# Attention phase: the value-projection matmuls, the splitting of the normalised head output and the block-sum copy are rescheduled across the Tensor, Scalar, Vector and GpSimd streams

A Trainium2 kernel in raw Bass, reviewed for correctness before it was run.

## The reference

~~~python
import numpy as np
import jax
import jax.numpy as jnp
def _softmax(x, axis=-1):
    return jax.nn.softmax(x, axis=axis)
def _gelu(x):
    return jax.nn.gelu(x, approximate=True)
def _silu(x):
    return jax.nn.silu(x)
def _sigmoid(x):
    return jax.nn.sigmoid(x)
def _layernorm(x, axis=-1, eps=1e-05):
    m = jnp.mean(x, axis=axis, keepdims=True)
    v = jnp.var(x, axis=axis, keepdims=True)
    return (x - m) / jnp.sqrt(v + eps)
def _scatter_add(tgt, idx, src, axis=0):
    return tgt.at[idx].add(src)
def _segment_sum(src, seg, n):
    return jax.ops.segment_sum(src, seg, n)
kernel_name = 'mk_seq_preln_d1_jaxref_r8_e99c20'
def setup_inputs(seed: int=0):
    np.random.seed(seed)
    _w = jnp.asarray
    def _L0_attn_setup():
        import jax, jax.numpy as jnp
        import numpy as np
        B, S, H = (1, 256, 512)
        NH = 32
        Q_LORA, KV_LORA = (192, 64)
        QK_NOPE, QK_ROPE = (128, 64)
        Q_HEAD = QK_NOPE + QK_ROPE
        V_HEAD = 128
        key = jax.random.key(seed)
        ks = jax.random.split(key, 12)
        def lin(k, out_d, in_d):
            s = 1.0 / np.sqrt(in_d)
            return jax.random.uniform(k, (out_d, in_d), jnp.float32, -s, s)
        return {'hidden_size': jax.random.normal(ks[0], (B, S, H), jnp.float32), 'Wq_c': lin(ks[1], Q_LORA, H), 'bq_c': jnp.zeros((Q_LORA,), jnp.float32), 'Wq_up': lin(ks[2], NH * Q_HEAD, Q_LORA), 'bq_up': jnp.zeros((NH * Q_HEAD,), jnp.float32), 'Wkv_c': lin(ks[3], KV_LORA + QK_ROPE, H), 'bkv_c': jnp.zeros((KV_LORA + QK_ROPE,), jnp.float32), 'Wkv_up': lin(ks[4], NH * (QK_NOPE + V_HEAD), KV_LORA), 'bkv_up': jnp.zeros((NH * (QK_NOPE + V_HEAD),), jnp.float32), 'Wo': lin(ks[5], H, V_HEAD), 'bo': jnp.zeros((H,), jnp.float32)}
    _L0_attn_in = _L0_attn_setup()
    def _L0_ffn_setup():
        import jax, jax.numpy as jnp
        import numpy as np
        import math
        D = 512
        TOKENS = (4, 256)
        P = 0.8
        def conn_dense(kernel, x):
            w = jnp.where(kernel, jnp.asarray(1.0, x.dtype), jnp.asarray(-1.0, x.dtype))
            return x @ w
        def ei_dense(x, kernel, scale, p):
            in_dim = x.shape[-1]
            ne = round(in_dim * p)
            x_exc = x[..., :ne]
            x_inh = x[..., ne:]
            xx = jnp.concatenate([x_exc, -p / (1.0 - p) * x_inh], axis=-1)
            return scale * conn_dense(kernel, xx)
        key = jax.random.key(seed)
        ks = jax.random.split(key, 4)
        x = jax.random.normal(ks[0], (*TOKENS, D), dtype=jnp.float32)
        k0 = jax.random.bernoulli(ks[1], 0.5, (D, D))
        k1 = jax.random.bernoulli(ks[2], 0.5, (D, D))
        k2 = jax.random.bernoulli(ks[3], 0.5, (D, D))
        s = jnp.asarray(1.0 / math.sqrt(D), dtype=jnp.float32)
        return {'x': x, 'k0': k0, 's0': s, 'k1': k1, 's1': s, 'k2': k2, 's2': s}
    _L0_ffn_in = _L0_ffn_setup()
    _d = {'L0_attn_hidden_size': _L0_attn_in['hidden_size'], 'L0_attn_Wq_c': _L0_attn_in['Wq_c'], 'L0_attn_bq_c': _L0_attn_in['bq_c'], 'L0_attn_Wq_up': _L0_attn_in['Wq_up'], 'L0_attn_bq_up': _L0_attn_in['bq_up'], 'L0_attn_Wkv_c': _L0_attn_in['Wkv_c'], 'L0_attn_bkv_c': _L0_attn_in['bkv_c'], 'L0_attn_Wkv_up': _L0_attn_in['Wkv_up'], 'L0_attn_bkv_up': _L0_attn_in['bkv_up'], 'L0_attn_Wo': _L0_attn_in['Wo'], 'L0_attn_bo': _L0_attn_in['bo'], 'L0_ffn_k0': _L0_ffn_in['k0'], 'L0_ffn_s0': _L0_ffn_in['s0'], 'L0_ffn_k1': _L0_ffn_in['k1'], 'L0_ffn_s1': _L0_ffn_in['s1'], 'L0_ffn_k2': _L0_ffn_in['k2'], 'L0_ffn_s2': _L0_ffn_in['s2']}
    _x0 = _d['L0_attn_hidden_size']
    _d['L0_attn_hidden_size'] = jax.random.normal(jax.random.fold_in(jax.random.key(seed), 1), (2, 1024, 512), dtype=_x0.dtype)
    del _x0
    return _d
def reference(L0_attn_hidden_size, L0_attn_Wq_c, L0_attn_bq_c, L0_attn_Wq_up, L0_attn_bq_up, L0_attn_Wkv_c, L0_attn_bkv_c, L0_attn_Wkv_up, L0_attn_bkv_up, L0_attn_Wo, L0_attn_bo, L0_ffn_k0, L0_ffn_s0, L0_ffn_k1, L0_ffn_s1, L0_ffn_k2, L0_ffn_s2):
    def _L0_attn_ref(hidden_size, Wq_c, bq_c, Wq_up, bq_up, Wkv_c, bkv_c, Wkv_up, bkv_up, Wo, bo):
        import jax, jax.numpy as jnp
        import numpy as np
        B, S, H = (1, 256, 512)
        NH = 32
        Q_LORA, KV_LORA = (192, 64)
        QK_NOPE, QK_ROPE = (128, 64)
        Q_HEAD = QK_NOPE + QK_ROPE
        V_HEAD = 128
        b, s, _ = hidden_size.shape
        q_c = hidden_size @ Wq_c.T + bq_c
        q = (q_c @ Wq_up.T + bq_up).reshape(b, s, NH, Q_HEAD).transpose(0, 2, 1, 3)
        kv = hidden_size @ Wkv_c.T + bkv_c
        kv_nope, kv_rope = (kv[..., :KV_LORA], kv[..., KV_LORA:])
        kvu = (kv_nope @ Wkv_up.T + bkv_up).reshape(b, s, NH, QK_NOPE + V_HEAD).transpose(0, 2, 1, 3)
        k_nope, v = (kvu[..., :QK_NOPE], kvu[..., QK_NOPE:])
        k_rope = jnp.broadcast_to(kv_rope[:, None, :, :], (b, NH, s, QK_ROPE))
        k = jnp.concatenate([k_nope, k_rope], axis=-1)
        scores = jnp.einsum('bhqd,bhkd->bhqk', q, k) / np.sqrt(Q_HEAD)
        attn = jax.nn.softmax(scores, axis=-1)
        o = jnp.einsum('bhqk,bhkv->bhqv', attn, v)
        out = jnp.einsum('bhsv,Hv->bsH', o, Wo) + bo
        return out
    def _L0_ffn_ref(x, k0, s0, k1, s1, k2, s2):
        import jax, jax.numpy as jnp
        import numpy as np
        import math
        D = 512
        TOKENS = (4, 256)
        P = 0.8
        def conn_dense(kernel, x):
            w = jnp.where(kernel, jnp.asarray(1.0, x.dtype), jnp.asarray(-1.0, x.dtype))
            return x @ w
        def ei_dense(x, kernel, scale, p):
            in_dim = x.shape[-1]
            ne = round(in_dim * p)
            x_exc = x[..., :ne]
            x_inh = x[..., ne:]
            xx = jnp.concatenate([x_exc, -p / (1.0 - p) * x_inh], axis=-1)
            return scale * conn_dense(kernel, xx)
        h = s0 * conn_dense(k0, x)
        h = jax.nn.relu(h) * 2.0
        h = ei_dense(h, k1, s1, P)
        h = jax.nn.relu(h) * 2.0
        return ei_dense(h, k2, s2, P)
    x = L0_attn_hidden_size
    x = x + _L0_attn_ref(_layernorm(x, axis=-1), L0_attn_Wq_c, L0_attn_bq_c, L0_attn_Wq_up, L0_attn_bq_up, L0_attn_Wkv_c, L0_attn_bkv_c, L0_attn_Wkv_up, L0_attn_bkv_up, L0_attn_Wo, L0_attn_bo)
    x = x + _L0_ffn_ref(_layernorm(x, axis=-1), L0_ffn_k0, L0_ffn_s0, L0_ffn_k1, L0_ffn_s1, L0_ffn_k2, L0_ffn_s2)
    return x
_drawn_inputs = setup_inputs
def setup_inputs(seed=0):
    import zlib
    import numpy as np
    out = dict(_drawn_inputs(seed))
    spreads = {'L0_attn_bq_c': (0.0, 0.8),
     'L0_attn_bq_up': (0.0, 0.8),
     'L0_attn_bkv_c': (0.0, 0.1),
     'L0_attn_bkv_up': (0.0, 0.1),
     'L0_attn_bo': (0.0, 0.1)}
    factors = {'L0_attn_Wq_c': 3.935, 'L0_attn_Wq_up': 3.698}
    for name, (base, spread) in spreads.items():
        noise = np.random.default_rng([zlib.crc32(name.encode()), seed]).standard_normal(out[name].shape)
        drawn = base * np.exp(spread * noise) if base else spread * noise
        out[name] = jnp.asarray(drawn.astype(out[name].dtype))
    for name, factor in factors.items():
        out[name] = (out[name] * factor).astype(out[name].dtype)
    return out
~~~

## The kernel before

This version passed the check below.

Parts that the change does not touch are left out, as marked.

~~~python
from contextlib import ExitStack
import numpy as np
import concourse.bass as bass
from concourse import mybir
F32 = mybir.dt.float32
F32R = mybir.dt.float32r
U8 = mybir.dt.uint8
ACT = mybir.ActivationFunctionType
ALU = mybir.AluOpType
AX = mybir.AxisListType
ds = bass.ds
P = 128
NH = 32
NOPE, ROPE, VH = 128, 64, 128
QHEAD = NOPE + ROPE
QL, KVL = 192, 64
QB = QL - P
HID = 512
KT = HID // P
BATCH, SEQ = 2, 1024
TOK = BATCH * SEQ
TT = TOK // P
BLK = 512
NB = TOK // BLK
UN = BLK // P
KEYT = SEQ // P
NG = NB * NH
EPS = 1e-5
SCALE = float(1.0 / np.sqrt(QHEAD))
EXC = round(HID * 0.8)
INH = float(np.float32(-0.8 / (1.0 - 0.8)))
R_WK, R_BK, R_BQ, R_QR, R_N = 256, 320, 321, 322, 450
HG = 4
def f32(ap):
    return ap.bitcast(F32)
def prepare(nc, dram, keep):
    with ExitStack() as ctx:
        sb = lambda n, s, d=F32: ctx.enter_context(nc.sbuf_tensor(n, s, d))
        ps = lambda n: ctx.enter_context(nc.psum_tensor(n, [P, 512], F32))
        sem = lambda n: ctx.enter_context(nc.semaphore(n))
# ... lines 41 to 68 left out
        W = 66
# ... lines 70 to 74 left out
        @block.gpsimd
        def _(pool):
            for free in (emptied, xnT_ready, proj_out, c_out, split_done, xn_used, *split_out):
                pool.sem_inc(free, 1)
            nc.gpsimd.memset(ident[:], 0.0).then_inc(const, 1)
            nc.gpsimd.memset(ones[:], 1.0).then_inc(const, 1)
            nc.gpsimd.memset(eps[:], EPS).then_inc(const, 1)
            pool.wait_ge(const, 3)
            nc.gpsimd.affine_select(out=ident[:], in_=ident[:], compare_op=ALU.not_equal, fill=1.0, base=0,
                                    pattern=[[-1, P]], channel_multiplier=1).then_inc(const, 1)
        @block.sync
        def _(sp):
# ... lines 87 to 94 left out
            for n in range(NB):
                sp.dma_start(x_all[:, UN * n:UN * (n + 1), :],
                             dram["x"][n * BLK:(n + 1) * BLK, :].rearrange("(t p) d -> p t d", p=P)).then_inc(x_in[n], 16)
            sp.dma_start(wqc[:], dram["wqcT"].rearrange("(k p) c -> p k c", p=P)).then_inc(w_in, 16)
            sp.dma_start(wkvc[:], dram["wkvcT"].rearrange("(k p) c -> p k c", p=P)).then_inc(w_in, 16)
# ... lines 100 to 111 left out
        def _(pe):
# ... lines 113 to 135 left out
            with pe.Fori(0, NB) as n:
# ... lines 137 to 143 left out
                for u in range(UN):
                    tok = slice(u * P, (u + 1) * P)
                    out = psD[:, u * NH:(u + 1) * NH]
                    mm(out, qaf[:, tok], wcA[:], start=True, stop=False)
                    mm(out, qbf[0:QB, tok], wcB[0:QB, :], start=False, stop=False)
                    last = mm(out, ones[:], bqk[:], start=False, stop=True)
                last.then_inc(c_done, 1)
                for u in range(UN):
                    tok = slice(u * P, (u + 1) * P)
                    last = nc.tensor.transpose(psN[:, u * KVL:(u + 1) * KVL], kvf[0:KVL, tok], ident[0:KVL, 0:KVL])
                last.then_inc(n_done, 1)
        @block.scalar
        def _(act):
            with act.Fori(0, groups // 2) as g2:
                for i in range(2):
                    act.wait_ge(absorbed, 2 * g2 + i + 1)
                    act.wait_ge(split_done, 2 * g2 + i + 1)
                    heads = ds((2 * g2 + i) * HG, HG)
                    nc.scalar.activation(full[:, :, 0, 0:KVL], vA[:, :, 0:KVL], ACT.Copy, scale=SCALE)
                    nc.scalar.activation(full[:, :, 1, 0:KVL], vB[:, :, 0:KVL], ACT.Copy, scale=SCALE)
                    nc.scalar.activation(wcA[:, heads], vA[:, :, KVL], ACT.Copy, scale=SCALE)
                    nc.scalar.activation(wcB[:, heads], vB[:, :, KVL], ACT.Copy, scale=SCALE)
                    nc.scalar.activation(keep["beff"][0:KVL, heads], vC[0:KVL, :, 1], ACT.Copy,
                                         scale=SCALE).then_inc(emptied, 1)
            act.wait_ge(step, TT * 2)
            act.wait_ge(const, 3)
            nc.scalar.activation(std[:], mv[:, :, 1], ACT.Sqrt, bias=eps[:]).then_inc(std_done, 1)
            with act.Fori(0, TT // 2) as t2:
                for i in range(2):
                    act.wait_ge(xn_used, 2 * t2 + i + 2)
                    nc.scalar.activation(xnT[:, :, ds((2 * t2 + i) * P, P)],
                                         psT[i][:].rearrange("p (k c) -> p k c", k=KT), ACT.Copy).then_inc(xnT_ready, 1)
            act.wait_ge(w_in, 48)
            with act.Fori(0, NB) as n:
# ... lines 178 to 182 left out
        def _(dve):
# ... lines 184 to 190 left out
            dve.wait_ge(bias_in, 16)
            link(v.tensor_scalar(keep["beff"][KVL:P, :], bqr[KVL:P, :], SCALE, None, ALU.mult))
            per = 4
            with dve.Fori(0, groups // 2) as g2:
                for i in range(2):
# ... lines 196 to 200 left out
                    v.scalar_tensor_tensor(out=bqk[:, heads], in0=raw[i][:, :, R_BK], scalar=SCALE,
                                           in1=raw[i][:, :, R_BQ], op0=ALU.mult, op1=ALU.mult)
                    v.tensor_scalar(full[:, :, :, KVL:P], raw[i][:, :, R_QR:R_N].rearrange("p h (s c) -> p h s c", s=2),
                                    SCALE, None, ALU.mult).then_inc(done, 1)
                    dve.wait_ge(emptied, g + 2)
                    dve.wait_ge(done, base + 1)
                    v.tensor_copy(high[:], full[:]).then_inc(done, 1)
                    dve.wait_ge(split_out[i], 16 * g2 + 1)
                    v.tensor_copy(split[i][:, :, 0, :], full[:, :, 0, :]).then_inc(done, 1)
                    v.tensor_copy(split[i][0:QB, :, 2, :], full[0:QB, :, 1, :]).then_inc(done, 1)
                    dve.wait_ge(done, base + 4)
                    v.tensor_tensor(split[i][:, :, 1, :], full[:, :, 0, :], f32(high[:, :, 0, :]), ALU.subtract)
                    v.tensor_tensor(split[i][QB:P, :, 2, :], full[QB:P, :, 1, :], f32(high[QB:P, :, 1, :]),
                                    ALU.subtract).then_inc(split_done, 1)
            for t in range(TT):
# ... lines 216 to 231 left out
            with dve.Fori(0, NB) as n:
                tok = ds(n * BLK, BLK)
                for j, (src, rows, hi, lo) in enumerate(((kvf, P, "kvTH", "kvTL"), (qaf, P, "qaH", "qaL"), (qbf, QB, "qbH", "qbL"))):
                    dve.wait_ge(proj_out, 3 * n + j + 2)
# ... lines 236 to 238 left out
                dve.wait_ge(c_done, n + 1)
                v.tensor_copy(keep["c_all"][:, ds(n * NH * UN, NH * UN)].rearrange("p (h u) -> p u h", h=NH),
                              psD[:, 0:UN * NH].rearrange("p (u h) -> p u h", u=UN)).then_inc(c_out, 1)
                dve.wait_ge(n_done, n + 1)
                four = psN[:, 0:UN * KVL].rearrange("p (u c) -> p u c", u=UN)
                v.tensor_copy(keep["kvn"][:, ds(UN * n, UN), 0:KVL], four).then_inc(step, 1)
                dve.wait_ge(step, 2 * TT + 1 + 4 * n + 4)
                v.tensor_tensor(keep["kvn"][:, ds(UN * n, UN), KVL:P], four, f32(keep["kvn"][:, ds(UN * n, UN), 0:KVL]),
                                ALU.subtract).then_inc(c_out, 1)
def event(g, k):
    if isinstance(g, int):
        if g == -1:
            return 1
        if g == NG or (g == NG - 1 and k > 6):
            return 9 * g + k - 3
    return 9 * g + k - 2
def bank(g, k, par):
    return event(g, k) % 2 if isinstance(g, int) else (par + k) % 2
def attention(nc, dram, keep):
    with ExitStack() as ctx:
        sb = lambda n, s, d=F32: ctx.enter_context(nc.sbuf_tensor(n, s, d))
        sem = lambda n: ctx.enter_context(nc.semaphore(n))
        weff = [sb(f"weff{i}", [P, 3, P], F32R) for i in range(2)]
        wv = [sb(f"wv{i}", [P, VH]) for i in range(2)]
        wvH = [sb(f"wvH{i}", [P, VH], F32R) for i in range(2)]
        wvHL = [sb(f"wvHL{i}", [P, VH], F32R) for i in range(2)]
        qeH = [sb(f"qeH{i}", [P, BLK], F32R) for i in range(2)]
        qeL = [sb(f"qeL{i}", [P, BLK], F32R) for i in range(2)]
        prob = [sb(f"prob{i}", [P, SEQ]) for i in range(UN)]
        PTH = [sb(f"PTH{i}", [P, KEYT, BLK], F32R) for i in range(2)]
        PTL = [sb(f"PTL{i}", [P, KEYT, BLK], F32R) for i in range(2)]
        onorm, onormH, onormLH = sb("onorm", [P, BLK]), sb("onormH", [P, BLK], F32R), sb("onormLH", [P, BLK], F32R)
        recip_row = [sb(f"recip_row{i}", [P, BLK]) for i in range(2)]
        mx, shift, rs, recip = (sb(n, [P, 2 * UN]) for n in ("mx", "shift", "rs", "recip"))
        bv, ones = sb("bv", [NH, VH]), sb("ones_row", [NH, BLK])
        unit = sb("unit_tile", [P, VH])
        S = ctx.enter_context(nc.psum_tensor("S", [P, 2, SEQ], F32))
        X = ctx.enter_context(nc.psum_tensor("X", [P, 2, BLK], F32))
        O = ctx.enter_context(nc.psum_tensor("O", [P, BLK], F32))
        V = ctx.enter_context(nc.psum_tensor("V", [P, BLK], F32))
# ... lines 279 to 281 left out
        names = ("bv_in", "ones_set", "scores_ready", "max_ready", "shift_ready", "probs_ready", "x_filled",
                 "high_out", "low_out", "recip_ready", "recip_out", "pv_done", "onorm_ready", "wv_done", "vsum_out",
                 "wv_split", "onorm_high", "onorm_low")
        (bv_in, ones_set, scores_ready, max_ready, shift_ready, probs_ready, x_filled, high_out, low_out,
         recip_ready, recip_out, pv_done, onorm_ready, wv_done, vsum_out,
         wv_split, onorm_high, onorm_low) = (sem(n) for n in names)
        ident = keep["ident"]
        block = ctx.enter_context(nc.Block())
        def steps(eng, body, after=2):
            for b in range(NB):
                for h in (0, 1):
                    body(b * NH + h, b, h, h)
                with eng.Fori(1, NH // 2 - 1) as pair:
                    for par in range(2):
                        body(b * NH + 2 * pair + par, b, 2 * pair + par, par)
                for h in (NH - 2, NH - 1):
                    body(b * NH + h, b, h, h % 2)
            for g in range(NG, NG + after):
                body(g, NB, g - NG, g % 2)
        def exists(g):
            return not isinstance(g, int) or 0 <= g < NG
        def turns(g, par):
            return g // 2 + 1 if isinstance(g, int) else (g - par) // 2 + 1
        @block.sync
        def _(sp):
            def load(g, weights, par):
                if not isinstance(g, int) or g >= 2:
                    sp.wait_ge(x_filled, event(g - 3, 6))
                sp.dma_start(f32(weff[par][:].rearrange("p t c -> p (t c)")), weights).then_inc(weff_in[par], 16)
            load(0, dram["weff_h"][0], 0)
            load(1, dram["weff_h"][1], 1)
            two_on = dram["weff_h"][2:NH]
            sp.dma_start(bv[:], dram["bv"]).then_inc(bv_in, 16)
            def body(g, b, h, par):
                if exists(g - 1):
                    last = 1 - par
                    sp.wait_ge(recip_ready, g)
                    with nc.allow_non_contiguous_dma(reason="512 numbers, turned from columns into a row"):
                        sp.dma_start(dram["row"][last].rearrange("(u p) -> p u", p=P),
                                     recip[:, last * UN:(last + 1) * UN]).then_inc(recip_out, 16)
                    sp.wait_ge(recip_out, 16 * g)
                    sp.dma_start(recip_row[last][:], dram["row"][last].partition_broadcast(P)).then_inc(row_in[last], 16)
                if exists(g + 2):
                    load(g + 2, two_on[h] if not isinstance(g, int) else dram["weff_h"][(h + 2) % NH], par)
            steps(sp, body, after=1)
        @block.gpsimd
        def _(pool):
            copied = sem("wv_copied")
            nc.gpsimd.memset(ones[:], 1.0).then_inc(ones_set, 1)
            nc.gpsimd.memset(unit[:], 1.0).then_inc(ones_set, 1)
            pool.wait_ge(ones_set, 2)
            def body(g, b, h, par):
                if exists(g):
                    if not isinstance(g, int) or g >= 2:
                        pool.wait_ge(wv_split, g - 1)
                    pool.dma_start(wv[par][:], dram["wv"][h]).then_inc(wv_in[par], 16)
                if exists(g - 1):
                    i = 1 - par
                    if not isinstance(g, int) or g >= 3:
                        pool.wait_ge(wv_done, g - 2)
                    pool.wait_ge(wv_in[i], 16 * turns(g - 1, i))
                    nc.gpsimd.tensor_tensor(wvH[i][:], wv[i][:], unit[:], ALU.mult).then_inc(copied, 1)
                    nc.gpsimd.tensor_tensor(wvHL[i][0:KVL, :], wv[i][0:KVL, :], unit[0:KVL, :], ALU.mult)
                    pool.wait_ge(copied, g)
                    nc.gpsimd.tensor_tensor(wvHL[i][KVL:P, :], wv[i][KVL:P, :], f32(wvH[i][KVL:P, :]),
                                            ALU.subtract).then_inc(wv_split, 1)
                if exists(g - 2):
                    pool.wait_ge(onorm_high, g - 1)
                    nc.gpsimd.tensor_tensor(onormLH[0:KVL, :], onorm[0:KVL, :], f32(onormH[0:KVL, :]),
                                            ALU.subtract).then_inc(onorm_low, 1)
            steps(pool, body)
        @block.tensor
        def _(pe):
            mm = nc.tensor.matmul
            def free_bank(g, k, par):
                if not isinstance(g, int) or event(g, k) > 2:
                    pe.wait_ge(low_out, event(g, k) - 2)
                return X[:, bank(g, k, par), :]
            def project_queries(g, par):
                out = free_bank(g, 6, par)
                nxt = g + 1
                pe.wait_ge(weff_in[1 - par], 16 * turns(nxt, 1 - par))
                b = nxt // NH if isinstance(g, int) else block_now[0]
                tok = slice(b * BLK, (b + 1) * BLK)
                w = weff[1 - par]
                mm(out, w[:, 0, :], keep["qaH"][:, tok], start=True, stop=False)
                mm(out, w[:, 0, :], keep["qaL"][:, tok], start=False, stop=False)
                mm(out, w[:, 1, :], keep["qaH"][:, tok], start=False, stop=False)
                mm(out, w[:, 2, :], keep["qbH"][:, tok], start=False, stop=False)
                mm(out, w[0:QB, 2, :], keep["qbL"][0:QB, tok], start=False, stop=True).then_inc(x_filled, 1)
            def transposes(g, par, unit, k, part):
                out = free_bank(g, k, par)
                for j in range(4):
                    last = nc.tensor.transpose(out[:, j * P:(j + 1) * P],
                                               prob[unit][:, (4 * part + j) * P:(4 * part + j + 1) * P], ident[:])
                last.then_inc(x_filled, 1)
            block_now = [0]
            project_queries(-1, 1)
            def body(g, b, h, par):
                block_now[0] = b
                on, one, two = exists(g), exists(g - 1), exists(g - 2)
                def scores(u):
                    if u == 0:
                        pe.wait_ge(low_out, event(g - 1, 6))
                    if not isinstance(g, int) or 4 * g + u >= 2:
                        pe.wait_ge(probs_ready, 4 * g + u - 1)
                    q = slice(u * P, (u + 1) * P)
                    for c in range(2):
                        keys = slice((b // 2) * SEQ + c * BLK, (b // 2) * SEQ + (c + 1) * BLK)
                        out = S[:, u % 2, c * BLK:(c + 1) * BLK]
                        mm(out, qeH[par][:, q], keep["kvTH"][:, keys], start=True, stop=False)
                        mm(out, qeH[par][:, q], keep["kvTL"][:, keys], start=False, stop=False)
                        last = mm(out, qeL[par][:, q], keep["kvTH"][:, keys], start=False, stop=True)
                    last.then_inc(scores_ready, 1)
                def pv(back, first, end):
                    batch = ((g - back) // NH if isinstance(g, int) else b) // 2
                    for n in range(first, end):
                        kt, src = n // 2, (PTH, PTL)[n % 2]
                        ins = mm(O[:], keep["kvn"][:, batch * KEYT + kt, :], src[par if back == 2 else 1 - par][:, kt, :],
                                 start=(n == 0), stop=(n == 2 * KEYT - 1))
                    if end == 2 * KEYT:
                        ins.then_inc(pv_done, 1)
                if on:
                    scores(0)
                if one:
                    pe.wait_ge(probs_ready, 4 * g - 1)
                    transposes(g, par, 2, 0, 0)
                if two:
                    pe.wait_ge(low_out, event(g - 1, 3))
                    pv(2, 8, 10)
                if one:
                    transposes(g, par, 2, 1, 1)
                if two:
                    pv(2, 10, 12)
                    pv(2, 12, 16)
                if on:
                    scores(1)
                if one:
                    pe.wait_ge(probs_ready, 4 * g)
                    transposes(g, par, 3, 2, 0)
                if one:
                    transposes(g, par, 3, 3, 1)
                if on:
                    scores(2)
                    pe.wait_ge(probs_ready, 4 * g + 1)
                    transposes(g, par, 0, 4, 0)
                if one:
                    if not isinstance(g, int) or g >= 2:
                        pe.wait_ge(onorm_ready, g - 1)
                    pe.wait_ge(low_out, event(g, 2))
                    pv(1, 0, 2)
                if on:
                    transposes(g, par, 0, 5, 1)
                if one:
                    pv(1, 2, 4)
                if two:
                    pe.wait_ge(wv_split, g - 1)
                    pe.wait_ge(onorm_high, g - 1)
                    pe.wait_ge(onorm_low, g - 1)
                    mm(V[:], wvH[par][:], onormH[:], start=False, stop=False)
                    mm(V[:], wvHL[par][:], onormLH[:], start=False, stop=isinstance(h, int) and h == 1).then_inc(wv_done, 1)
                if one:
                    pv(1, 4, 6)
                if exists(g + 1) and on:
                    project_queries(g, par)
                if on:
                    scores(3)
                    pe.wait_ge(probs_ready, 4 * g + 2)
                    transposes(g, par, 1, 7, 0)
                if one:
                    pv(1, 6, 8)
                if on:
                    transposes(g, par, 1, 8, 1)
                if isinstance(h, int) and h == 1 and on:
                    if b:
                        pe.wait_ge(vsum_out, b)
                    else:
                        pe.wait_ge(bv_in, 16)
                        pe.wait_ge(ones_set, 1)
                    mm(V[:], bv[:], ones[:], start=True, stop=False)
            steps(pe, body)
        @block.scalar
        def _(act):
            def high(g, k, par, u, part, p):
                act.wait_ge(x_filled, event(g, k))
                nc.scalar.activation(PTH[p][:, 4 * part:4 * part + 4, u * P:(u + 1) * P],
                                     X[:, bank(g, k, par), :].rearrange("p (k c) -> p k c", k=4), ACT.Copy).then_inc(high_out, 1)
            def high_q(g, h, par):
                act.wait_ge(x_filled, event(g, 6))
                nc.scalar.activation(qeH[1 - par][:], X[:, bank(g, 6, par), :], ACT.Identity,
                                     bias=keep["beff"][:, ds(h, 1)]).then_inc(high_out, 1)
            high_q(-1, 0, 1)
            def body(g, b, h, par):
                on, one = exists(g), exists(g - 1)
                def exp(u):
                    col = par * UN + u
                    act.wait_ge(shift_ready, 4 * g + u + 1)
                    nc.scalar.activation(prob[u][:], S[:, u % 2, :], ACT.Exp, bias=shift[:, col:col + 1],
                                         accum_out=rs[:, col:col + 1]).then_inc(probs_ready, 1)
                for u in range(2):
                    if u == 1 and exists(g - 2):
                        if not isinstance(g, int) or g >= 3:
                            act.wait_ge(wv_done, g - 2)
                        act.wait_ge(onorm_ready, g - 1)
                        nc.scalar.activation(onormH[:], onorm[:], ACT.Copy)
                        nc.scalar.activation(onormLH[KVL:P, :], onorm[0:KVL, :], ACT.Copy).then_inc(onorm_high, 1)
                    if one:
                        high(g, 2 * u, par, 2 + u, 0, 1 - par)
                        high(g, 2 * u + 1, par, 2 + u, 1, 1 - par)
                    if on:
                        exp(u)
                if on:
                    if not isinstance(g, int) or g >= 2:
                        act.wait_ge(pv_done, g - 1)
                    high(g, 4, par, 0, 0, par)
                    high(g, 5, par, 0, 1, par)
                    exp(2)
                    if exists(g + 1):
                        high_q(g, h + 1 if not isinstance(g, int) else (h + 1) % NH, par)
                    high(g, 7, par, 1, 0, par)
                    high(g, 8, par, 1, 1, par)
                    exp(3)
            steps(act, body)
        @block.vector
        def _(dve):
            v = nc.vector
            def low(g, k, par, u, part, p):
                dve.wait_ge(high_out, event(g, k))
                at = (slice(None), slice(4 * part, 4 * part + 4), slice(u * P, (u + 1) * P))
                v.tensor_tensor(PTL[p][at], X[:, bank(g, k, par), :].rearrange("p (k c) -> p k c", k=4), f32(PTH[p][at]),
                                ALU.subtract).then_inc(low_out, 1)
            def low_q(g, h, par):
                dve.wait_ge(high_out, event(g, 6))
                v.scalar_tensor_tensor(out=qeL[1 - par][:], in0=X[:, bank(g, 6, par), :], scalar=keep["beff"][:, ds(h, 1)],
                                       in1=f32(qeH[1 - par][:]), op0=ALU.add, op1=ALU.subtract).then_inc(low_out, 1)
            low_q(-1, 0, 1)
            def body(g, b, h, par):
                on, one, two = exists(g), exists(g - 1), exists(g - 2)
                def maximum(u):
                    col = par * UN + u
                    dve.wait_ge(scores_ready, 4 * g + u + 1)
                    v.reduce_max(mx[:, col:col + 1], S[:, u % 2, :], AX.X).then_inc(max_ready, 1)
                def negated(u):
                    col = par * UN + u
                    bias = keep["c_all"][:, ds((b * NH + h) * UN + u, 1)]
                    dve.wait_ge(max_ready, 4 * g + u + 1)
                    v.scalar_tensor_tensor(out=shift[:, col:col + 1], in0=mx[:, col:col + 1], scalar=bias, in1=bias,
                                           op0=ALU.add, op1=ALU.subtract, reverse1=True).then_inc(shift_ready, 1)
                for u in range(2):
                    if u == 1 and two:
                        dve.wait_ge(pv_done, g - 1)
                        dve.wait_ge(row_in[par], 16 * turns(g - 2, par))
                        if not isinstance(g, int) or g >= 3:
                            dve.wait_ge(wv_done, g - 2)
                        v.tensor_tensor(onorm[:], O[:], recip_row[par][:], ALU.mult).then_inc(onorm_ready, 1)
                    if on:
                        maximum(u)
                    if one:
                        low(g, 2 * u, par, 2 + u, 0, 1 - par)
                    if on:
                        negated(u)
                    if one:
                        low(g, 2 * u + 1, par, 2 + u, 1, 1 - par)
                    if u == 0 and one:
                        dve.wait_ge(probs_ready, 4 * g)
                        if not isinstance(g, int) or g >= 3:
                            dve.wait_ge(recip_out, 16 * (g - 2))
                        v.reciprocal(recip[:, (1 - par) * UN:(2 - par) * UN],
                                     rs[:, (1 - par) * UN:(2 - par) * UN]).then_inc(recip_ready, 1)
                if isinstance(h, int) and h == 1 and b:
                    dve.wait_ge(wv_done, b * NH)
                    v.tensor_copy(keep["vsum"][:, (b - 1) * BLK:b * BLK], V[:]).then_inc(vsum_out, 1)
                if on:
                    for u in (2, 3):
                        k = 4 if u == 2 else 7
                        if u == 3 and exists(g + 1):
                            low_q(g, h + 1 if not isinstance(g, int) else (h + 1) % NH, par)
                        maximum(u)
                        low(g, k, par, u - 2, 0, par)
                        negated(u)
                        low(g, k + 1, par, u - 2, 1, par)
            steps(dve, body)
def feed_forward(nc, dram, keep):
    with ExitStack() as ctx:
        sb = lambda n, s, d=F32: ctx.enter_context(nc.sbuf_tensor(n, s, d))
        ps = lambda n: ctx.enter_context(nc.psum_tensor(n, [P, 512], F32))
        sem = lambda n: ctx.enter_context(nc.semaphore(n))
        flags = sb("flags", [P, 3, KT, HID], U8)
        w = sb("ffn_w", [P, 3, KT, HID], F32R)
        wo, bo = sb("wo", [P, HID]), sb("bo", [P, HID])
        sc, sc2 = sb("sc", [P, 3]), sb("sc2", [P, 3])
        row, row2 = sb("row", [P, KT]), sb("row2", [P, KT, 2])
        eps, spare = sb("eps4", [P, 1]), sb("spare", [P, 1])
        vs = sb("vs", [P, BLK])
        x1 = sb("x1", [P, TT, HID])
        xn2, y = sb("xn2", [P, UN, HID]), sb("y", [P, UN, HID])
        st, mv, std, rstd = sb("st4", [P, UN, 6]), sb("mv4", [P, UN, 2]), sb("std4", [P, UN]), sb("rstd4", [P, UN])
        aH = [sb(f"aH{i}", [P, KT, BLK], F32R) for i in range(3)]
        aL = [sb(f"aL{i}", [P, KT, BLK], F32R) for i in range(3)]
        hf = [sb(f"hf{i}", [P, BLK]) for i in range(2)]
        L = [ps(f"L{i}") for i in range(4)]
        C = [ps(f"C{i}") for i in range(4)]
        x_in = [sem(f"x1_in{n}") for n in range(NB)]
        names = ("c_in", "s_in", "k_in", "vs_ready", "projected", "turned", "layers_done", "row_ready", "const4", "w_ready",
                 "x_bo", "summed", "stats", "std4_done", "rstd4_done", "normed", "high_in", "split_in", "relu_done",
                 "split_h", "y_done", "stored")
        (c_in, s_in, k_in, vs_ready, projected, turned, layers_done, row_ready, const, w_ready, x_bo, summed, stats, std_done,
         rstd_done, normed, high_in, split_in, relu_done, split_h, y_done, stored) = (sem(n) for n in names)
        ident = keep["ident"]
        block = ctx.enter_context(nc.Block())
        def turns(eng, head, tail):
            head(0)
            with eng.Fori(0, NB - 1) as n:
# ... lines 595 to 597 left out
        def _(sp):
            sp.dma_start(wo[:], dram["woT"]).then_inc(c_in, 16)
            sp.dma_start(bo[:], dram["bo"].partition_broadcast(P)).then_inc(c_in, 16)
            for n in range(NB):
                sp.dma_start(x1[:, UN * n:UN * (n + 1), :],
                             dram["x"][n * BLK:(n + 1) * BLK, :].rearrange("(t p) d -> p t d", p=P)).then_inc(x_in[n], 16)
            with sp.Fori(0, NB) as n:
                sp.wait_ge(y_done, UN * n + UN + 1)
                sp.dma_start(dram["out"][ds(n * BLK, BLK), :].rearrange("(t p) d -> p t d", p=P), y[:]).then_inc(stored, 16)
            sp.wait_ge(stored, 16 * NB + 1)
        @block.gpsimd
        def _(pool):
            for free in (stored, y_done):
                pool.sem_inc(free, 1)
            nc.gpsimd.memset(row[:], 1.0).then_inc(row_ready, 1)
            nc.gpsimd.memset(eps[:], EPS).then_inc(row_ready, 1)
            pool.wait_ge(row_ready, 2)
            nc.gpsimd.affine_select(out=row[:], in_=row[:], compare_op=ALU.is_ge, fill=INH, base=EXC - 1,
                                    pattern=[[-P, KT]], channel_multiplier=-1).then_inc(row_ready, 1)
            pool.wait_ge(k_in, 48)
            nc.gpsimd.tensor_scalar(w[:, 0], flags[:, 0], 2.0, -1.0, ALU.mult, ALU.add).then_inc(w_ready, 1)
            pool.wait_ge(const, 1)
            for j in (1, 2):
                for k in range(KT):
# ... lines 622 to 625 left out
        def _(pe):
            mm = nc.tensor.matmul
            pe.wait_ge(c_in, 32)
            def project(n):
                pe.wait_ge(vs_ready, n + 1)
                for t in range(UN):
                    mm(C[t][:], vs[:, t * P:(t + 1) * P], wo[:], start=True, stop=True).then_inc(projected, 1)
            def turn(n):
                pe.wait_ge(normed, UN * n + UN)
# ... lines 635 to 638 left out
            def hidden(layer):
                for m in range(KT):
                    cols = slice(m * P, (m + 1) * P)
                    for k in range(KT):
                        mm(L[m][:], w[:, layer, k, cols], aH[layer][:, k, :], start=(k == 0), stop=False)
                        last = mm(L[m][:], w[:, layer, k, cols], aL[layer][:, k, :], start=False, stop=(k == KT - 1))
                    last.then_inc(layers_done, 1)
            def head(n):
                project(n)
                turn(n)
            def tail(n, nxt):
# ... lines 650 to 652 left out
                hidden(0)
                if nxt is not None:
                    project(nxt)
                pe.wait_ge(w_ready, 3)
                pe.wait_ge(split_h, 2 * KT * n + KT)
                hidden(1)
                if nxt is not None:
                    turn(nxt)
                pe.wait_ge(split_h, 2 * KT * n + 2 * KT)
                for t in range(UN):
                    tok = slice(t * P, (t + 1) * P)
                    for k in range(KT):
                        mm(L[t][:], aH[2][:, k, tok], w[:, 2, k, :], start=(k == 0), stop=False)
                        last = mm(L[t][:], aL[2][:, k, tok], w[:, 2, k, :], start=False, stop=(k == KT - 1))
                    last.then_inc(layers_done, 1)
            turns(pe, head, tail)
        @block.scalar
        def _(act):
# ... lines 671 to 673 left out
            def copy_sum(n):
                nc.scalar.activation(vs[:], keep["vsum"][:, ds(n * BLK, BLK)], ACT.Copy).then_inc(vs_ready, 1)
            def deviation(n):
                act.wait_ge(stats, 2 * UN * n + 2 * UN)
                nc.scalar.activation(std[:], mv[:, :, 1], ACT.Sqrt, bias=eps[:]).then_inc(std_done, 1)
            def high(n):
                for k in range(KT):
                    act.wait_ge(turned, KT * n + k + 1)
                    nc.scalar.activation(aH[0][:, k, :], C[k][:], ACT.Copy).then_inc(high_in, 1)
            def relu(n, layer):
                for m in range(KT):
# ... lines 685 to 691 left out
            def head(n):
                copy_sum(n)
                act.wait_ge(row_ready, 3)
                deviation(n)
                high(n)
                act.wait_ge(const, 1)
            def tail(n, nxt):
                if nxt is not None:
                    act.wait_ge(projected, UN * nxt)
                    copy_sum(nxt)
                relu(n, 0)
                if nxt is not None:
                    deviation(nxt)
                relu(n, 1)
                if nxt is not None:
                    high(nxt)
            turns(act, head, tail)
        @block.vector
        def _(dve):
# ... lines 711 to 754 left out
            def tail(n, nxt):
                split(n, 0)
                if nxt is not None:
                    norm(nxt)
                split(n, 1)
# ... lines 760 to 768 left out
def layer(nc, dram):
    with ExitStack() as ctx:
        sb = lambda c, n, s, d=F32: c.enter_context(nc.sbuf_tensor(n, s, d))
# ... lines 772 to 808 left out
def kernel(**inputs):
# ... lines 810 to 813 left out
    dram = {n: nc.dram_tensor("in_" + n, v.shape, mybir.dt.from_np(v.dtype), kind="ExternalInput").ap()
            for n, v in arrays.items()}
    dram["out"] = nc.dram_tensor("out", (TOK, HID), F32, kind="ExternalOutput").ap()
    dram["weff"] = nc.dram_tensor("weff_scratch", (NH // HG, HG, P, 3 * P), F32, kind="Internal").ap()
    dram["weff_h"] = dram["weff"].rearrange("g h p c -> (g h) p c")
    dram["row"] = nc.dram_tensor("row_scratch", (2, BLK), F32, kind="Internal").ap()
# ... lines 820 to 823 left out
~~~

## The change

The change takes the value projection of head g-2 off the critical path of the attention loop. The Tensor engine issues the two `V` matmuls after the next head's query projection. The Scalar engine drains the transposes first and splits its two copies of `onorm` apart, each with its own increment of `onorm_high`, so that GpSimd can start its subtraction after the first. The Vector engine's copy of the finished block sum moves behind `low_q` to match the later matmuls.

~~~diff
--- before.py
+++ after.py
@@ -345,9 +345,9 @@
                     pool.wait_ge(copied, g)
                     nc.gpsimd.tensor_tensor(wvHL[i][KVL:P, :], wv[i][KVL:P, :], f32(wvH[i][KVL:P, :]),
                                             ALU.subtract).then_inc(wv_split, 1)
                 if exists(g - 2):
-                    pool.wait_ge(onorm_high, g - 1)
+                    pool.wait_ge(onorm_high, 2 * g - 3)
                     nc.gpsimd.tensor_tensor(onormLH[0:KVL, :], onorm[0:KVL, :], f32(onormH[0:KVL, :]),
                                             ALU.subtract).then_inc(onorm_low, 1)
             steps(pool, body)
         @block.tensor
@@ -433,18 +433,18 @@
                 if on:
                     transposes(g, par, 0, 5, 1)
                 if one:
                     pv(1, 2, 4)
-                if two:
-                    pe.wait_ge(wv_split, g - 1)
-                    pe.wait_ge(onorm_high, g - 1)
-                    pe.wait_ge(onorm_low, g - 1)
-                    mm(V[:], wvH[par][:], onormH[:], start=False, stop=False)
-                    mm(V[:], wvHL[par][:], onormLH[:], start=False, stop=isinstance(h, int) and h == 1).then_inc(wv_done, 1)
                 if one:
                     pv(1, 4, 6)
                 if exists(g + 1) and on:
                     project_queries(g, par)
+                if two:
+                    pe.wait_ge(wv_split, g - 1)
+                    pe.wait_ge(onorm_high, 2 * g - 2)
+                    pe.wait_ge(onorm_low, g - 1)
+                    mm(V[:], wvH[par][:], onormH[:], start=False, stop=False)
+                    mm(V[:], wvHL[par][:], onormLH[:], start=False, stop=isinstance(h, int) and h == 1).then_inc(wv_done, 1)
                 if on:
                     scores(3)
                     pe.wait_ge(probs_ready, 4 * g + 2)
                     transposes(g, par, 1, 7, 0)
@@ -478,24 +478,26 @@
                     act.wait_ge(shift_ready, 4 * g + u + 1)
                     nc.scalar.activation(prob[u][:], S[:, u % 2, :], ACT.Exp, bias=shift[:, col:col + 1],
                                          accum_out=rs[:, col:col + 1]).then_inc(probs_ready, 1)
                 for u in range(2):
+                    if one:
+                        high(g, 2 * u, par, 2 + u, 0, 1 - par)
+                        high(g, 2 * u + 1, par, 2 + u, 1, 1 - par)
                     if u == 1 and exists(g - 2):
                         if not isinstance(g, int) or g >= 3:
                             act.wait_ge(wv_done, g - 2)
                         act.wait_ge(onorm_ready, g - 1)
-                        nc.scalar.activation(onormH[:], onorm[:], ACT.Copy)
-                        nc.scalar.activation(onormLH[KVL:P, :], onorm[0:KVL, :], ACT.Copy).then_inc(onorm_high, 1)
-                    if one:
-                        high(g, 2 * u, par, 2 + u, 0, 1 - par)
-                        high(g, 2 * u + 1, par, 2 + u, 1, 1 - par)
+                        nc.scalar.activation(onormH[:], onorm[:], ACT.Copy).then_inc(onorm_high, 1)
                     if on:
                         exp(u)
                 if on:
                     if not isinstance(g, int) or g >= 2:
                         act.wait_ge(pv_done, g - 1)
                     high(g, 4, par, 0, 0, par)
                     high(g, 5, par, 0, 1, par)
+                if exists(g - 2):
+                    nc.scalar.activation(onormLH[KVL:P, :], onorm[0:KVL, :], ACT.Copy).then_inc(onorm_high, 1)
+                if on:
                     exp(2)
                     if exists(g + 1):
                         high_q(g, h + 1 if not isinstance(g, int) else (h + 1) % NH, par)
                     high(g, 7, par, 1, 0, par)
@@ -547,16 +549,16 @@
                         if not isinstance(g, int) or g >= 3:
                             dve.wait_ge(recip_out, 16 * (g - 2))
                         v.reciprocal(recip[:, (1 - par) * UN:(2 - par) * UN],
                                      rs[:, (1 - par) * UN:(2 - par) * UN]).then_inc(recip_ready, 1)
-                if isinstance(h, int) and h == 1 and b:
-                    dve.wait_ge(wv_done, b * NH)
-                    v.tensor_copy(keep["vsum"][:, (b - 1) * BLK:b * BLK], V[:]).then_inc(vsum_out, 1)
-                if on:
-                    for u in (2, 3):
-                        k = 4 if u == 2 else 7
-                        if u == 3 and exists(g + 1):
-                            low_q(g, h + 1 if not isinstance(g, int) else (h + 1) % NH, par)
+                for u in (2, 3):
+                    k = 4 if u == 2 else 7
+                    if u == 3 and exists(g + 1) and on:
+                        low_q(g, h + 1 if not isinstance(g, int) else (h + 1) % NH, par)
+                    if u == 3 and isinstance(h, int) and h == 1 and b:
+                        dve.wait_ge(wv_done, b * NH)
+                        v.tensor_copy(keep["vsum"][:, (b - 1) * BLK:b * BLK], V[:]).then_inc(vsum_out, 1)
+                    if on:
                         maximum(u)
                         low(g, k, par, u - 2, 0, par)
                         negated(u)
                         low(g, k + 1, par, u - 2, 1, par)
~~~

## The check

The check is the build for the chip, then a run in the instruction-level simulator with its race detector on. The run must end, and the outputs must be finite and agree with the reference within bounds. The ways it can end:

A. it passes
B. a data race: two accesses to the same memory (SBUF, PSUM or DRAM) that nothing orders, a PSUM bank conflict among them
C. a semaphore race: a wait that different increments can meet, or an increment or clear that is not ordered with a wait and can change what the wait sees
D. deadlock or hang: instructions wait on each other for ever, whether the build finds the cycle, the simulator stops, or the run times out
E. NaN or inf turns up in an output or on the way
F. wrong values: finite, but they differ from the reference by more than the check allows
G. a read of memory that was never written or still holds another tile's data, or an access out of bounds
H. the build refuses the kernel: no space, an operand or instruction that the hardware rules do not allow, or a check of the builder such as low-precision accumulation
I. the chip stops the program with an error

## The review, before the run

**`onorm_high` counts.** Only the Scalar stream increments it, twice in every body with `exists(g - 2)`. Body 2 gives 1 and 2, and body g gives 2g-3 (`onormH`) and 2g-2 (`onormLH[KVL:P]`). GpSimd waits for `2 * g - 3`, which is the `onormH` it reads. The Tensor engine waits for `2 * g - 2`, which is both copies. The second copy stands outside `if on`, so bodies 128 and 129 also issue it. The last Tensor wait is 256 at g=129, and the total is 2·128 = 256. One in-order engine makes every increment, so no wait can be met by the wrong one.

**`onormH` and `onormLH` reuse.** The last readers are the `V` matmuls of body g-1, which wait for GpSimd's `onorm_low` and raise `wv_done` to g-2. The Scalar stream still has `act.wait_ge(wv_done, g - 2)` before its first copy, and the second copy follows in program order. GpSimd's write to `onormLH[0:KVL]` is behind the first increment, so it inherits that wait. The two engines write disjoint partitions.

**`onorm` overwritten early?** This is the main danger of the late second copy. The Vector engine writes `onorm` in body g+1 after `wv_done` reaches g-1. That is the matmul pair of body g, which waited for `onorm_high` 2g-2 and `onorm_low` g-1. All three readers have therefore finished.

**PTH and X on the Scalar stream.** `high(g,2)` and `high(g,3)` now run before the `onorm_ready` wait. They write `PTH[1-par]`, last read by `pv` for head g-3. That read is closed by `pv_done` g-2, which the Scalar stream waited for in body g-1. The order of `high_out` events, 0 to 8, is unchanged. X banks are still released by `low_out`, two events back.

**Deadlock, middle of a body.**
- The `V` matmuls need the second Scalar copy, which follows `high(g,5)`. That needs transposes 4 and 5, and both are earlier in the Tensor stream.
- `high(g,4)` needs `pv_done` g-1, raised by `pv(2, 12, 16)` much earlier in the same body.
- `project_queries(g)` needs `low_out` event(g,4), which the Vector engine produces in its u=2 step.
- Vector's `onorm` in body g needs the `V` pair of body g-1, and that pair needs nothing from body g.
- GpSimd in body g waits for `wv_done` g-2 and then 2g-3, and both come before the pair it feeds.

**Deadlock, block boundary.** This is the place that deserves the least trust. At g = 32b+1 the Vector stream runs u=2, then `low_q`, then waits `wv_done` for 32b, which is g-1, the pair of this same body. That pair sits after `project_queries` and before `scores(3)`. Its only Vector dependencies are `low_out` event(g,4) and `onorm_ready`, both earlier in the Vector stream. The old copy position, before u=2, would have made a cycle; the new one does not. Transposes 7 and 8 need `low_out` events 5 and 6, both before the copy.

**V bank.** The `start=True` matmul with `bv` still waits for `vsum_out` b, so the copy finishes before the bank is restarted. As the Trainium skill's PSUM page says, a start clears accumulate bits for its whole bank on the 32-partition quadrants that its output touches, which for `V` is all four. V fills one bank alone, so interleaved groups in X, S and O are untouched.

**Tail.** At g=129, `on` and `one` are false and b=4, h=1. The new `for u in (2, 3)` loop is outside `if on`, so the last copy still runs, waiting for 128 with 128 pairs issued. `low_q` keeps `exists(g + 1) and on`, so g=127 and g=128 issue none.

**Implicit orderings lost.** Nothing used `x_filled` event 6 as evidence that the `V` pair had finished. `onorm`, `wvH`, `wvHL` and `vsum` each have an explicit `wv_done` wait.

**Rest.** Shapes, dtypes, partition offsets and arithmetic are the same instructions in another order. The new wait expressions are affine in g, like the existing `4 * g + u`.

A 93%, B 2%, C 1%, D 2%, E 0.3%, F 0.7%, G 0.3%, H 0.5%, I 0.2%

Forecast: A

## The result

The version passed the check.

## An earlier try

An earlier version of this change deadlocked:

~~~text
DeadlockException: Deadlock detected!
simulate(): machine quiescent with 22 timeline(s) still parked — deadlock:
  core 0 I-2208: parked on SemWait { wait: SyncWait { sync_type: semaphore, id: 139, ant_name: Some("low_out"), wait_mode: sem_ge_imm, wait_value: Some(299), wait_reg: None }, receive_overhead_ns: 12 }
  core 0 I-4551: parked on DeviceAcquire { device: Engine { engine: Activation, component: WAIT_STAGE }, role: OTHER, parts: DeviceParts { mask: 65535, mode: 0 } }
  core 0 I-4551: parked on SemWait { wait: SyncWait { sync_type: semaphore, id: 135, ant_name: Some("shift_ready"), wait_mode: sem_ge_imm, wait_value: Some(135), wait_reg: None }, receive_overhead_ns: 8 }
  core 0 I-4553: parked on DeviceAcquire { device: Engine { engine: Activation, component: WAIT_STAGE }, role: OTHER, parts: DeviceParts { mask: 65535, mode: 0 } }
  core 0 I-4555: parked on DeviceAcquire { device: Engine { engine: Activation, component: WAIT_STAGE }, role: OTHER, parts: DeviceParts { mask: 65535, mode: 0 } }
  core 0 I-4557: parked on DeviceAcquire { device: Engine { engine: Activation, component: WAIT_STAGE }, role: OTHER, parts: DeviceParts { mask: 65535, mode: 0 } }
[cut]
~~~

From that version to this one:

~~~diff
--- before.py
+++ after.py
@@ -544,26 +544,26 @@
                         negated(u)
                     if one:
                         low(g, 2 * u + 1, par, 2 + u, 1, 1 - par)
                     if u == 0 and one:
                         dve.wait_ge(probs_ready, 4 * g)
                         if not isinstance(g, int) or g >= 3:
                             dve.wait_ge(recip_out, 16 * (g - 2))
                         v.reciprocal(recip[:, (1 - par) * UN:(2 - par) * UN],
                                      rs[:, (1 - par) * UN:(2 - par) * UN]).then_inc(recip_ready, 1)
-                if isinstance(h, int) and h == 1 and b:
-                    dve.wait_ge(wv_done, b * NH)
-                    v.tensor_copy(keep["vsum"][:, (b - 1) * BLK:b * BLK], V[:]).then_inc(vsum_out, 1)
-                if on:
-                    for u in (2, 3):
-                        k = 4 if u == 2 else 7
-                        if u == 3 and exists(g + 1):
-                            low_q(g, h + 1 if not isinstance(g, int) else (h + 1) % NH, par)
+                for u in (2, 3):
+                    k = 4 if u == 2 else 7
+                    if u == 3 and exists(g + 1) and on:
+                        low_q(g, h + 1 if not isinstance(g, int) else (h + 1) % NH, par)
+                    if u == 3 and isinstance(h, int) and h == 1 and b:
+                        dve.wait_ge(wv_done, b * NH)
+                        v.tensor_copy(keep["vsum"][:, (b - 1) * BLK:b * BLK], V[:]).then_inc(vsum_out, 1)
+                    if on:
                         maximum(u)
                         low(g, k, par, u - 2, 0, par)
                         negated(u)
                         low(g, k + 1, par, u - 2, 1, par)
             steps(dve, body)
 def feed_forward(nc, dram, keep):
     with ExitStack() as ctx:
         sb = lambda n, s, d=F32: ctx.enter_context(nc.sbuf_tensor(n, s, d))
         ps = lambda n: ctx.enter_context(nc.psum_tensor(n, [P, 512], F32))
~~~

## Which parts matter

Each of these was run through the same check:

- the change without its part at lines 437 to 442 (from `if two:`) of the kernel before: read memory that it had not written, or went out of bounds ("RuntimeError: Attempt to read data for sbuf tensor onormLH (id: 65) accessed memory that's potentially conflicting with /   - xnT (line 38, ")
- the change without its part at lines 447 to 447 (from `if on:`) of the kernel before: deadlocked ("DeadlockException: Deadlock detected! / simulate(): machine quiescent with 14 timeline(s) still parked — deadlock: /   core 0 I-1741: parked on DeviceAcquire { device: Engine { engine: PE, component: WAIT_STAGE }, role: OTHER, parts: DeviceParts { mask: 65535, mode: 0 } }")
- the change without its part at lines 498 to 558 (from `exp(2)`) of the kernel before: deadlocked ("DeadlockException: Deadlock detected! / simulate(): machine quiescent with 7 timeline(s) still parked — deadlock: /   core 0 I-1648: parked on SemWait { wait: SyncWait { sync_type: semaphore, id: 147, ant_name: Some("onorm_high"), wait_mode: sem_ge_reg, wait_value: None, wait_reg: Some("PE_tmp_1645") }, receive_overhead_ns: 12 }")

## Why

**Result.** The version passed. Its riskiest point is the block boundary, and the earlier try shows that point failing.

**The `vsum` copy at a block boundary.** Take g = 33, b = 1, h = 1.
- On the Tensor engine, `project_queries(g, par)` now stands before the `V` pair. Its `free_bank(g, 6, par)` asks `low_out` for event(33, 6) - 2 = 301 - 2 = 299, which is event(33, 4).
- In the earlier try the Vector copy still stood before the `u in (2, 3)` loop, so it came before `low(g, 4, ...)`, which makes 299.
- That copy waits for `wv_done` 32, which the pair of body 33 raises.
- So the Tensor engine waited in `project_queries` for a subtraction behind the copy, while the copy waited for a pair behind `project_queries`.

The printed waits fit: `low_out` at 299, and `shift_ready` at 135 = 4·33 + 3, which is `exp(2)` of the same body. The Vector engine's own wait is not among the lines printed, so its place in the cycle comes from the code.

In the passing version the copy follows `low(g, 4, ...)`, `negated(2)`, `low(g, 5, ...)` and `low_q`, and precedes `maximum(3)`. `low_q` needs `project_queries`, which is before the pair. `maximum(3)` needs `scores(3)`, which is after it. Both streams now agree on the order.

**`onorm_high` counts two per head.** Body g gives 2g-3 for `onormH` and 2g-2 for `onormLH[KVL:P, :]`. The Tensor wait is `pe.wait_ge(onorm_high, 2 * g - 2)`.
- One run kept the old pair as well, with its wait at g-1. At g = 2 that is 1, which the first copy alone meets, while GpSimd's half raises `onorm_low` to 1. The run stopped on a read of `onormLH` that clashed with `xnT`. Only the `V` matmuls read `onormLH`, and the moved pair waits for both copies, so the old pair fits. A Tensor wait of 2g-3 would have the same value at g = 2 (not run).
- Another run left out the second copy, together with the Vector move. The Tensor engine then parked on `onorm_high` through a register. By the code, body 2 asks for 2 and gets 1, and the Scalar copy of body 3 needs `wv_done` 1, which that parked pair would raise.

**Leaving out the new pair.** With the old one deleted, nothing raises `wv_done`. By the code, the first waits on it for a value above 0 are in body 3 on Scalar, Vector and GpSimd. That deadlock shows only that the pair is needed; it does not test where the pair stands.

**Reuse of `onorm`.** The second Scalar copy reads `onorm` later than before. The next write in body g+1 is behind `wv_done` g-1, which the pair of body g raises after `onorm_high` 2g-2 and `onorm_low` g-1.

**The tail.** The second copy and the `u in (2, 3)` loop stand outside `if on`, so bodies 128 and 129 run them. With the copy under `if on`, body 128 would reach 252 + 1 = 253 against a wait of 254 (not run).

**Not settled.** No run isolates the moved `high` calls or GpSimd's 2g-3. The Vector move is isolated by the earlier try, which lacks nothing else of this version. With g-1, GpSimd in body 3 would ask for 2, which body 2 already gave, so it could read `onormH` before the new copy (not run).

## On a chip

The order rests on semaphore waits in the code and on each engine's own instruction order, so it does not lean on the simulator's timing. No timing or chip run is shown, so whether the new order is faster on a chip rests on nothing shown.

## The review in hindsight

The forecast was right. The deciding step was the block boundary, which the review named as least trusted: "The old copy position, before u=2, would have made a cycle; the new one does not." The earlier try deadlocked with the copy in that position, and the printed `low_out` value of 299 is the `project_queries` wait of body 33.

One sentence there is looser than the code. "Its only Vector dependencies are `low_out` event(g,4) and `onorm_ready`" leaves out the Vector work of u = 0 and u = 1 that the pair also stands behind: the `shift_ready` values for `exp(0)` and `exp(1)`, the `low_out` values for the pv matmuls, and those for transposes 2 to 5. All of it precedes u = 2 in the Vector stream, so the conclusion holds.

The `onorm_high` arithmetic of two increments per body was also right. The two left-out runs that touched it failed in line with that count.

## What to carry to other kernels

When an instruction that raises a semaphore moves later in one engine's stream, look for every wait it now stands behind, then check that the engine waiting for it does not hold those answers further down its own stream. Do this at the rare trips too: here the cycle closed only where the block sum is copied out.

When one increment becomes two, restate every wait on that semaphore; an old value can be met by the first half alone and let a reader in before the second half is written.
